# A change to a kernel

A Trainium2 kernel in raw Bass. Each change is traced through the code before it is run; then its result is given, and at the end why.

## The inputs

From the reference program:

~~~python
kernel_name = 'mk_decoder_postln_d1_seqx_r2_7bffa7'
~~~

The reference program's inputs, by name, type and shape:

~~~text
x: float32 [8, 512, 512]
ctx_1024: float32 [8, 512, 512]
mask_1_bf0: bool [1]
L0_attn_Wq: float32 [512, 512]
L0_attn_bq: float32 [512]
L0_attn_Wk: float32 [512, 512]
L0_attn_bk: float32 [512]
L0_attn_Wv: float32 [512, 512]
L0_attn_bv: float32 [512]
L0_attn_W0: float32 [512, 512]
L0_attn_b0: float32 [512]
L0_xattn_Wq: float32 [512, 512]
L0_xattn_Wk: float32 [512, 512]
L0_xattn_Wv: float32 [512, 512]
L0_xattn_Wo: float32 [512, 512]
L0_ffn_Win: float32 [512, 64]
L0_ffn_bin_: float32 [64]
L0_ffn_W1: float32 [64, 16]
L0_ffn_b1: float32 [64, 16]
L0_ffn_W2: float32 [64, 16]
L0_ffn_b2: float32 [64]
L0_ffn_Wout: float32 [64, 512]
L0_ffn_bout: float32 [512]
~~~

## The kernel

This version passes the check below. Parts that the changes do not touch are left out, as marked.

~~~python
from contextlib import ExitStack
import concourse.bass as bass
import numpy as np
from concourse import mybir
from concourse.alu_op_type import AluOpType as ALU
F32 = mybir.dt.float32
F32R = mybir.dt.float32r
ACT = mybir.ActivationFunctionType
AX = mybir.AxisListType
B, S, D = 8, 512, 512
H = 16
HD = D // H
P = 128
KT = D // P
QT = S // P
NGRP = 4
NC = 4
STEPS = NGRP * KT
LEAD = 6
EPS = 1e-5
M, INNER = 64, 16
FT = M * INNER // P
# ... lines 23 to 26 left out
        before, each = self.counts[name]
        return k if self.b is None else self.b * each + (before + k)
    def later(self, name, k, back):
        before, _ = self.counts[name]
# ... lines 31 to 35 left out
def attention_layer(nc, rope, source, second, resid, weights, out_dram, sums_dram, consts):
    wq_d, wk_d, wv_d, wo_d, bq_d, bk_d, bv_d, bo_d, table_d = weights
# ... lines 38 to 45 left out
    lead = []
    for s in range(LEAD):
        lead += max_slots(s)[:2] + ([("mt", 0)] if s == 4 else []) + max_slots(s)[2:]
    turn = [] if rope else [("turn", t) for t in range(QT)]
    att = []
    for n in range(STEPS):
        s = n + LEAD
        ms = max_slots(s) if s < H else []
        att += ms[:2] + ([("mt", (n + 2) // 4)] if n in (2, 6, 10) else []) + ms[2:]
    X0 = ring_order(turn + lead)
    X1 = ring_order(att + turn + lead)
    X2 = ring_order(att)
    nsplit = 4 if rope else 8
    COUNTS = {
# ... lines 60 to 66 stand in the diff
    with ctx:
        def sb(name, shape, dt=F32):
            return ctx.enter_context(nc.sbuf_tensor(("self_" if rope else "cross_") + name, shape, dt))
        def sem(name):
            return ctx.enter_context(nc.semaphore(("self_" if rope else "cross_") + name))
        Wh = [sb(f"w{n}_hi", [P, KT, D], F32R) for n in "qkv"]
        Wl = [sb(f"w{n}_lo", [P, KT, D], F32R) for n in "qkv"]
        Wo = sb("wo", [P, NGRP, D])
        qstk = sb("q_stack", [P, H, S], F32R)
        kstk = sb("k_stack", [P, H, S], F32R)
        xh = sb("x_hi", [P, KT, S], F32R)
        xl = sb("x_lo", [P, KT, S], F32R)
        O = sb("o", [P, NGRP, S])
        V = sb("v", [P, QT, D])
# ... lines 81 to 86 stand in the diff
        ssum = sb("ssum", [P, S])
        rsum = sb("rsum", [P, 16])
        rbc = sb("rbc", [P, S])
        bo = sb("bo", [P, D])
        ident = sb("ident", [P, P])
        ones = sb("ones", [P, 32])
# ... lines 93 to 98 stand in the diff
        st = sb("bn_stats", [P, 6])
        mv = sb("bn_mv", [P, 2, 2])
        lns = sb("ln_small", [P, 2, 4])
        G = [ctx.enter_context(nc.psum_tensor(f"{'self' if rope else 'cross'}_g{i}", [P, 512], F32)) for i in range(4)]
        X = [ctx.enter_context(nc.psum_tensor(f"{'self' if rope else 'cross'}_x{i}", [P, 512], F32)) for i in range(2)]
        OP = ctx.enter_context(nc.psum_tensor(f"{'self' if rope else 'cross'}_o_acc", [P, 512], F32))
        SP_ = ctx.enter_context(nc.psum_tensor(f"{'self' if rope else 'cross'}_s_acc", [P, 512], F32))
        def x_tile(at, k):
            return X[(k + (0 if at.b is None else len(X0))) % 2]
        w_in = [sem(f"w_in{i}") for i in range(3)]
        small_in, wo_in = sem("small_in"), sem("wo_in")
        w_hi, w_lo = sem("w_hi"), sem("w_lo")
        const_ready, bo_sum, bo_ready, bvb_ready, bvo_copied = (
# ... lines 112 to 122 stand in the diff
        o_full, o_copied, s_full, s_copied = sem("o_full"), sem("o_copied"), sem("s_full"), sem("s_copied")
        spread_in, recip_done, recip_out, rbc_in, o_ready = (
            sem("spread_in"), sem("recip_done"), sem("recip_out"), sem("rbc_in"), sem("o_ready"))
        res_in = [sem("res_in0"), sem("res_in1")]
# ... lines 127 to 133 stand in the diff
            for i, w in enumerate((wq_d, wk_d, wv_d)):
                sp.dma_start(prob[:, i], w).then_inc(w_in[i], 16)
                if i == 0:
# ... lines 137 to 142 stand in the diff
                sp.dma_start(bo[:, :], bo_d).then_inc(small_in, 16)
            sp.dma_start(Wo[:, :, :], wo_d).then_inc(wo_in, 16)
            def load_stage(at, b, t):
                if rope:
                    sp.wait_ge(x_split, at("split", max(t - 1, 0)))
                elif t < 2:
                    sp.wait_ge(x_full, at("x", 0))
                else:
# ... lines 151 to 159 stand in the diff
                parts = ((part_hi, part_hi, part_lo), (part_hi, part_lo, part_hi))[which]
                for a in range(NGRP):
                    for r, part in enumerate(parts):
                        sp.dma_start(dst[32 * r:32 * r + 32, 4 * a:4 * a + 4, :].bitcast(F32),
                                     part[32 * a:32 * a + 32]).then_inc(stack_in[a], 16)
            def max_rows(at, a, k):
                sp.wait_ge(negmax_ready, at("negmax", k))
                for r in range(2):
                    sp.dma_start(qstk[96 + r:97 + r, 4 * a:4 * a + 4, :].bitcast(F32),
                                 negm_hl[:, r, :].bitcast(F32)).then_inc(max_rows_in, 16)
            def spread(at, g):
                sp.wait_ge(s_copied, at("group", g + 1))
                sp.dma_start(rsum[:, :], ssum[0:P:32, :]).then_inc(spread_in, 16)
# ... lines 173 to 175 left out
            def recip_load(at, g):
# ... lines 177 to 179 left out
                src = bass.AP(sums_dram.tensor, g * NC * S, [[S, NC], [0, 32], [1, S]])
                sp.dma_start(rbc[:, :], src).then_inc(rbc_in, 16)
            def load_res(at, b, t):
                if t >= 2:
                    sp.wait_ge(y_out[t % 2], at("tile_dma", 16))
                sp.dma_start(res[:, t % 2], resid[b, t]).then_inc(res_in[t % 2], 16)
            def store(at, b, t):
                sp.wait_ge(ln_out, at("tile", t + 1))
                sp.dma_start(out_dram[b, t], res[:, t % 2]).then_inc(y_out[t % 2], 16)
# ... lines 189 to 195 left out
                recip_store(at, 0)
                recip_load(at, 0)
                spread(at, 1)
                max_rows(at, 3, 3)
                recip_store(at, 1)
                recip_load(at, 1)
                if not last:
                    for t in range(2, 4):
                        load_stage(at, b + 1, t)
                spread(at, 2)
                recip_store(at, 2)
                recip_load(at, 2)
            def project(at, b, first):
# ... lines 209 to 238 stand in the diff
                    load_res(at, b - 1, 3)
                max_rows(at, 0, 1 if first else NGRP)
                if not first:
                    store(at, b - 1, 2)
                    store(at, b - 1, 3)
                for t in range(2):
                    if not first:
                        sp.wait_ge(y_out[t], at("tile_dma", 32))
                    load_res(at, b, t)
            at = At(COUNTS)
            for t in range(2, 4):
                load_stage(at, 0, t)
            sp.wait_ge(w_lo, 3)
# ... lines 252 to 261 left out
            for t in range(2):
                store(at, b, t)
            for t in range(2, 4):
                load_res(at, b, t)
            for t in range(2, 4):
                store(at, b, t)
            for t in range(2):
                sp.wait_ge(y_out[t], at("tile_dma", 32))
        @block.gpsimd
        def _(pool):
            pool.memset(ident[:, :], 0.0).then_inc(const_ready, 1)
            pool.memset(ones[:, :], 1.0).then_inc(const_ready, 1)
            pool.memset(half[:, :], -0.5).then_inc(const_ready, 1)
            pool.memset(minus[:, :], -1.0).then_inc(const_ready, 1)
            pool.memset(eps[:, :], EPS).then_inc(const_ready, 1)
            pool.wait_ge(const_ready, 5)
            pool.memset(kstk[96:128, :, :].bitcast(F32), 1.0).then_inc(const_ready, 1)
# ... lines 279 to 289 stand in the diff
                if rope:
                    pool.tensor_tensor(sl, sl, bo[:, :], ALU.add).then_inc(bias_added, 1)
                    pool.wait_ge(bias_added, at("tile", t + 1))
                pool.wait_ge(g_evac, at("g", order[("out", t)] + 1))
                pool.tensor_tensor(sl, sl, rout[:, :], ALU.add).then_inc(r_added, 1)
            def ln_scalars(at, t):
                s, m = lns[:, t % 2], mv[:, t % 2]
                k = 4 * t
                pool.wait_ge(ln_stats, at("tile", t + 1))
                if t >= 2:
                    pool.wait_ge(ln_out, at("tile", t - 1))
                pool.tensor_tensor(s[:, 0:1], m[:, 1:2], eps[:, :], ALU.add).then_inc(ln_small, 1)
                pool.tensor_tensor(s[:, 1:2], m[:, 0:1], minus[:, :], ALU.mult).then_inc(ln_small, 1)
# ... lines 303 to 305 left out
                pool.tensor_tensor(s[:, 3:4], s[:, 1:2], s[:, 2:3], ALU.mult).then_inc(ln_small, 1)
            def attention(at):
                for g in range(NGRP):
                    for c in range(NC):
                        for kt in (0, 1):
                            pool.wait_ge(g_evac, at("g", G1[("score", KT * g + kt, c)] + 1))
                        if c == 0 and g > 0:
                            pool.wait_ge(s_full, at("group", g))
                        pool.tensor_tensor(acc[:, c], prob[:, (KT * g) % 3, c], prob[:, (KT * g + 1) % 3, c],
                                           ALU.add).then_inc(acc_added, 1)
                    for c in range(NC):
                        pool.wait_ge(g_evac, at("g", G1[("score", KT * g + 2, c)] + 1))
                        pool.wait_ge(acc_added, at("acc", 8 * g + c + 1))
                        pool.tensor_tensor(acc[:, c], acc[:, c], prob[:, (KT * g + 2) % 3, c],
                                           ALU.add).then_inc(acc_added, 1)
# ... lines 321 to 327 stand in the diff
                    ln_scalars(at, 0)
# ... lines 329 to 335 stand in the diff
                    add_res(at, 3, order)
                    ln_scalars(at, 3)
            def acc_free(at):
                if rope:
                    pool.wait_ge(unit_split, at("unit", 2 * KT))
                else:
                    pool.wait_ge(x_split, at("split", KT))
            if rope:
                pool.wait_ge(small_in, 64)
                pool.wait_ge(bvo_copied, 1)
                pool.tensor_tensor(bo[:, :], bo[:, :], rout[:, :], ALU.add).then_inc(bo_ready, 1)
                pool.wait_ge(bo_ready, 1)
            at = At(COUNTS)
# ... lines 349 to 356 left out
            attention(at)
            for t in range(QT):
                add_res(at, t, G2)
                ln_scalars(at, t)
        @block.scalar
        def _(act):
            for i in range(3):
                act.wait_ge(w_in[i], 16)
                act.activation(Wh[i][:, :, :], prob[:, i], ACT.Identity).then_inc(w_hi, 1)
            def wait_g(at, k):
                act.wait_ge(g_full, at("g", k + 1))
            def unit(at, u, k):
                wait_g(at, k)
# ... lines 370 to 376 stand in the diff
                act.activation(V[:, t], G[k % 4][:, :], ACT.Copy).then_inc(g_evac, 1)
            def rout_copy(at, t, k):
                wait_g(at, k)
                if t:
                    act.wait_ge(r_added, at("tile", t))
                act.activation(rout[:, :], G[k % 4][:, :], ACT.Copy).then_inc(g_evac, 1)
            def normalised(at, t):
                act.wait_ge(ln_small, at("ln_small", 4 * t + 4))
                act.activation(res[:, t % 2], res[:, t % 2], ACT.Identity, bias=lns[:, t % 2, 3:4],
                               scale=lns[:, t % 2, 2:3]).then_inc(ln_out, 1)
            def copy_o(at, g):
                act.wait_ge(o_full, at("group", g + 1))
                act.activation(O[:, g], OP[:, :], ACT.Copy).then_inc(o_copied, 1)
# ... lines 390 to 392 left out
                    act.wait_ge(spread_in, at("group_dma", 16 * g))
                act.activation(ssum[:, :], SP_[:, :], ACT.Copy).then_inc(s_copied, 1)
            def attention(at):
                for a in range(NGRP):
                    act.wait_ge(stack_in[a], at("stack", 0))
                for n in range(STEPS):
                    for c in range(NC):
                        k = G1[("score", n, c)]
                        wait_g(at, k)
                        if n >= 3:
                            if c == 0:
                                act.wait_ge(p_used, at("p_used", n - 2))
                            g, kt = divmod(n - 3, KT)
# ... lines 406 to 414 stand in the diff
                    copy_o(at, 3)
                    act.wait_ge(p_used, at("p_used", STEPS))
                    act.wait_ge(acc_added, at("acc", 2 * H))
                unit(at, 0, order[("q", 0)])
                if not first:
                    copy_s(at, 3)
                for u in range(1, KT):
                    unit(at, u, order[("q", u)])
                if not first:
                    for t in range(2):
                        rout_copy(at, t, order[("out", t)])
                    normalised(at, 0)
                for u in range(KT):
                    unit(at, KT + u, order[("k", u)])
                    if not first and u == 1:
                        normalised(at, 1)
                for t in range(QT):
                    values(at, t, order[("v", t)])
                if not first:
                    rout_copy(at, 2, order[("out", 2)])
                    rout_copy(at, 3, order[("out", 3)])
# ... lines 436 to 439 left out
            if rope:
# ... lines 441 to 444 left out
            if rope:
# ... lines 446 to 451 left out
            attention(at)
            copy_o(at, 3)
            copy_s(at, 3)
            for t in range(QT):
                rout_copy(at, t, G2[("out", t)])
                normalised(at, t)
        @block.vector
        def _(dve):
            seq = [0]
            def link(ins):
                ins.then_inc(dve_seq, 1)
                seq[0] += 1
                dve.wait_ge(dve_seq, seq[0])
# ... lines 465 to 470 stand in the diff
                if i == 0 and rope:
                    dve.wait_ge(small_in, 64)
                    dve.wait_ge(const_ready, 7)
                    for a in range(NGRP):
                        dve.tensor_scalar(O[:, a, 0:P], ident[:, :], 0.0, bv[:, a:a + 1],
                                          ALU.mult, ALU.add).then_inc(bvb_ready, 1)
            def split_self(at, t):
                dve.wait_ge(stage_in[t % 2], at("stage", 16 * (t // 2 + 1)))
                link(dve.tensor_copy(xh[:, t], stage[:, t % 2]))
                dve.tensor_tensor(xl[:, t], stage[:, t % 2], xh[:, t], ALU.subtract).then_inc(x_split, 1)
            def split_turned(at, t, k):
                dve.wait_ge(x_full, at("x", k + 1))
                src = x_tile(at, k)[:, :].rearrange("p (k t) -> p k t", k=KT)
                hi, lo = xh[:, :, P * t:P * t + P], xl[:, :, P * t:P * t + P]
                link(dve.tensor_copy(hi, src))
                dve.tensor_tensor(lo, src, hi, ALU.subtract).then_inc(x_done, 1)
            def split_context(at, t):
                if t == 0:
# ... lines 489 to 507 stand in the diff
            def reduce(at, k, s, qt):
                a, c = divmod(s, NC)
                dve.wait_ge(x_full, at("x", k + 1))
                dve.reduce_max(mx[:, a % 2, 4 * c + qt:4 * c + qt + 1], x_tile(at, k)[:, :], AX.X).then_inc(x_done, 1)
            def negate(at, k, n):
                dve.wait_ge(x_full, at("x", k + 1))
                if at.later("max_rows", 32 * (n - 1), 0) or n > 1:
                    dve.wait_ge(max_rows_in, at("max_rows", 32 * (n - 1)))
                dve.tensor_scalar(negm[:, :], x_tile(at, k)[0:16, 0:P], -1.0, None, ALU.mult).then_inc(x_done, 1)
                dve.wait_ge(x_done, at("x", k + 1))
                link(dve.tensor_copy(negm_hl[:, 0], negm[:, :]))
                dve.tensor_tensor(negm_hl[:, 1], negm[:, :], negm_hl[:, 0], ALU.subtract).then_inc(negmax_ready, 1)
            def recip(at, g):
                dve.wait_ge(spread_in, at("group_dma", 16 * (g + 1)))
                dve.reciprocal(rsum[:, :], rsum[:, :]).then_inc(recip_done, 1)
            def scale_o(at, g):
                dve.wait_ge(rbc_in, at("group_dma", 16 * (g + 1)))
                dve.wait_ge(o_copied, at("group", g + 1))
                dve.tensor_tensor(O[:, g], O[:, g], rbc[:, :], ALU.mult).then_inc(o_ready, 1)
            def stats(at, t):
# ... lines 528 to 530 left out
                link(dve.bn_stats(st[:, :], res[:, t % 2]))
                dve.bn_aggr(mv[:, t % 2], st[:, :]).then_inc(ln_stats, 1)
            def attention(at, last):
                order = X2 if last else X1
                for n in range(STEPS):
                    s = n + LEAD
                    for qt in range(QT):
                        if s < H:
                            reduce(at, order[("max", s, qt)], s, qt)
                        if qt == 1:
                            if n in (2, 6, 10):
                                negate(at, order[("mt", (n + 2) // 4)], (n + 2) // 4)
                            if n in (7, 11, 15):
                                recip(at, n // 4 - 1)
                            if n in (9, 13):
                                scale_o(at, n // 4 - 2)
                    if n in (11, 12, 13, 14) and not last:
                        t = n - 11
                        if rope:
                            split_self(at, t)
                        else:
# ... lines 552 to 573 stand in the diff
                        if s == 4 and qt == 1:
                            negate(at, xorder[("mt", 0)], 1 if first else NGRP)
                    if not first and s in (2, 4):
                        stats(at, 2 if s == 2 else 3)
            at = At(COUNTS)
            for t in range(4):
                if rope:
                    split_self(at, t)
                else:
                    split_turned(at, t, X0[("turn", t)])
            project(at, True, G0, X0)
            with dve.Fori(0, B - 1) as b:
                restart()
                at = At(COUNTS, b)
# ... lines 588 to 591 left out
            attention(at, True)
            recip(at, 3)
            scale_o(at, 3)
            for t in range(QT):
                stats(at, t)
        @block.tensor
        def _(pe):
            def g_bank(at, k):
                if at.later("g", k - 3, 0):
                    pe.wait_ge(g_evac, at("g", k - 3))
                return G[k % 4]
            def x_bank(at, k):
                if at.later("x", k - 1, 0):
                    pe.wait_ge(x_done, at("x", k - 1))
# ... lines 606 to 612 stand in the diff
                        last = pe.matmul(bank[:, :], w[:, kt, ms], x[:, kt, :], start=n == 0, stop=n == 3 * KT - 1)
                        n += 1
                last.then_inc(g_full, 1)
                return last
            def project_v(at, t, k):
                bank = g_bank(at, k)
                ts = slice(P * t, P * t + P)
                n = 0
                for kt in range(KT):
                    for x, w in ((xh, Wh[2]), (xh, Wl[2]), (xl, Wh[2])):
                        last = pe.matmul(bank[:, :], x[:, kt, ts], w[:, kt, :], start=n == 0, stop=n == 3 * KT - 1)
                        n += 1
                last.then_inc(g_full, 1)
            def out_part(at, t, a, k):
                bank = g_bank(at, k) if a == 0 else G[k % 4]
                last = pe.matmul(bank[:, :], O[:, a, P * t:P * t + P], Wo[:, a, :], start=a == 0, stop=a == NGRP - 1)
                if a == NGRP - 1:
# ... lines 630 to 638 left out
            def turn(at, t, k):
                bank = x_bank(at, k)
                pe.wait_ge(stage_in[t % 2], at("stage", 16 * (t // 2 + 1)))
                for kt in range(KT):
                    last = pe.transpose(bank[:, P * kt:P * kt + P], stage[:, t % 2, P * kt:P * kt + P], ident[:, :])
                last.then_inc(x_full, 1)
            def weighted(at, n):
                a, kt = divmod(n, KT)
                pe.wait_ge(g_evac, at("g", G1[("score", n, NC - 1)] + 1))
                if kt == 0:
                    if a:
                        pe.wait_ge(o_copied, at("group", a))
                for c in range(NC):
                    h = NC * c + a
                    last = pe.matmul(OP[32 * c:32 * c + 32, :], V[:, kt, HD * h:HD * h + HD], prob[:, n % 3, c],
                                     start=kt == 0, stop=kt == KT - 1, tile_position=(0, 32 * c))
                if kt < KT - 1:
                    last.then_inc(p_used, 1)
                    return
                last.then_inc(o_full, 1)
                if a:
                    pe.wait_ge(s_copied, at("group", a))
                for c in range(NC):
                    last = pe.matmul(SP_[32 * c:32 * c + 32, :], ones[:, :], prob[:, n % 3, c],
                                     start=True, stop=False, tile_position=(0, 32 * c))
                last.then_inc(p_used, 1)
            def sum_rest(at, g):
                pe.wait_ge(acc_added, at("acc", 8 * g + 8))
                for c in range(NC):
                    last = pe.matmul(SP_[32 * c:32 * c + 32, :], ones[:, :], acc[:, c],
                                     start=False, stop=True, tile_position=(0, 32 * c))
                last.then_inc(s_full, 1)
            def attention(at, last):
                order, xorder = (G2, X2) if last else (G1, X1)
                for n in range(STEPS):
                    a, kt = divmod(n, KT)
                    if kt == 0:
                        pe.wait_ge(max_rows_in, at("max_rows", 32 * a))
                    s = n + LEAD
                    for c in range(NC):
                        k = order[("score", n, c)]
                        bank = g_bank(at, k)
                        pe.matmul(bank[:, :], kstk[0:98, NC * a + c, P * kt:P * kt + P], qstk[0:98, NC * a + c, :],
# ... lines 682 to 692 stand in the diff
                        turn(at, n - 11, xorder[("turn", n - 11)])
                weighted(at, STEPS - 1)
            def project(at, first, order, xorder):
                if first:
                    pe.wait_ge(w_lo, 1)
                if rope:
                    pe.wait_ge(x_split, at("split", KT))
                else:
                    pe.wait_ge(x_done, at("x", xorder[("turn", QT - 1)] + 1))
                for u in range(KT):
                    last = project_t(at, 0, u, order[("q", u)])
                    if u == 0 and not first:
                        sum_rest(at, 3)
                if not first:
                    pe.wait_ge(o_ready, at("group", NGRP))
                    for t in range(2):
                        for a in range(NGRP):
                            out_part(at, t, a, order[("out", t)])
                if first:
                    pe.wait_ge(w_lo, 3)
# ... lines 713 to 719 stand in the diff
                    if s % NC == 0:
                        pe.wait_ge(stack_in[s // NC], at("stack", 96))
                    for qt in range(QT):
                        max_score(at, s, qt, xorder[("max", s, qt)])
                        if s == 4 and qt == 1:
                            max_turn(at, 0, xorder[("mt", 0)], xorder[("max", NC - 1, QT - 1)])
                        if not first and s < 4 and qt % 2:
                            t, a = 2 + s // 2, 2 * (s % 2) + qt // 2
                            out_part(at, t, a, order[("out", t)])
            at = At(COUNTS)
            pe.wait_ge(const_ready, 7)
            if rope:
                pe.wait_ge(bvb_ready, NGRP)
                pe.wait_ge(wo_in, 16)
                for a in range(NGRP):
                    last = pe.matmul(SP_[:, :], O[:, a, 0:P], Wo[:, a, :], start=a == 0, stop=a == NGRP - 1)
# ... lines 736 to 748 left out
            pe.wait_ge(o_ready, at("group", NGRP))
            for t in range(QT):
                for a in range(NGRP):
                    out_part(at, t, a, G2[("out", t)])
def feed_forward(nc, z, weights, out_dram, consts):
# ... lines 754 to 758 left out
    COUNTS = {"g": (0, len(G1)), "t": (QT, QT), "batch": (1, 1), "after": (0, 1), "half": (2, 2),
              "stage": (32, 32), "tile": (0, QT), "after16": (0, 16), "ln_small": (0, 4 * QT),
              "contract": (0, FT)}
    ctx = ExitStack()
    with ctx:
        def sb(name, shape, dt=F32):
            return ctx.enter_context(nc.sbuf_tensor("ffn_" + name, shape, dt))
        def sem(name):
            return ctx.enter_context(nc.semaphore("ffn_" + name))
# ... lines 768 to 775 left out
        w1c, b1c, w2c = sb("w1", [P, FT]), sb("b1", [P, FT]), sb("w2", [P, FT])
# ... lines 777 to 780 left out
        stage = sb("stage", [P, 2, D])
        zh, zl = sb("z_hi", [P, KT, S], F32R), sb("z_lo", [P, KT, S], F32R)
        s32, s_h, s_l = sb("s", [P, S]), sb("s_hi", [P, S], F32R), sb("s_lo", [P, S], F32R)
        hid = sb("hidden", [P, 4, S])
        g32, g_h, g_l = sb("g", [P, S]), sb("g_hi", [P, S], F32R), sb("g_lo", [P, S], F32R)
        res, rout = sb("res", [P, QT, D]), sb("rout", [P, 2, D])
        st, mv, lns = sb("bn_stats", [P, 6]), sb("bn_mv", [P, QT, 2]), sb("ln_small", [P, QT, 4])
        G = [ctx.enter_context(nc.psum_tensor(f"fg{i}", [P, 512], F32)) for i in range(4)]
        T = [ctx.enter_context(nc.psum_tensor(f"ft{i}", [P, 512], F32)) for i in range(2)]
        SP_ = ctx.enter_context(nc.psum_tensor("f_s", [P, 512], F32))
        GP = ctx.enter_context(nc.psum_tensor("f_g", [P, 512], F32))
        small_in, big_in, stage_in = sem("small_in"), sem("big_in"), [sem("stage_in0"), sem("stage_in1")]
        const_ready, weights_ready = sem("const_ready"), sem("weights_ready")
        g_full, g_evac, t_full, t_done = sem("g_full"), sem("g_evac"), sem("t_full"), sem("t_done")
        s_full, s_split, c_split = sem("s_full"), sem("s_split"), sem("c_split")
        contracted = sem("contracted")
        res_in, y_out = [sem(f"res_in{t}") for t in range(QT)], [sem(f"y_out{t}") for t in range(QT)]
        bias_added, r_added, ln_stats, ln_small, ln_out = (
            sem("bias_added"), sem("r_added"), sem("ln_stats"), sem("ln_small"), sem("ln_out"))
        dve_seq = sem("dve_seq")
        block = ctx.enter_context(nc.Block())
        @block.sync
        def _(sp):
            for t in range(2):
                sp.dma_start(stage[:, t], z[0, t]).then_inc(stage_in[t], 16)
# ... lines 806 to 812 left out
            def load_stage(at, b, t):
                sp.wait_ge(t_full, at("t", max(t - 1, 0)))
                sp.dma_start(stage[:, t % 2], z[b, t]).then_inc(stage_in[t % 2], 16)
# ... lines 816 to 835 left out
        def _(pool):
# ... lines 837 to 846 left out
            def batch(at):
# ... lines 848 to 850 left out
                for t in range(QT):
                    pool.wait_ge(bias_added, at("tile", t + 1))
                    pool.wait_ge(g_evac, at("g", G1[("out", t)] + 1))
# ... lines 854 to 857 left out
            def ln_scalars(at, t):
# ... lines 859 to 862 left out
                pool.tensor_tensor(s[:, 1:2], m[:, 0:1], minus[:, :], ALU.mult).then_inc(ln_small, 1)
# ... lines 864 to 866 left out
                pool.tensor_tensor(s[:, 3:4], s[:, 1:2], s[:, 2:3], ALU.mult).then_inc(ln_small, 1)
# ... lines 868 to 871 left out
        def _(act):
            act.wait_ge(small_in, 80)
            def batch(at):
                for f in range(FT):
# ... lines 876 to 879 left out
                    act.activation(hid[:, f % 4], G[k % 4][:, :], ACT.Relu, bias=b1c[:, f:f + 1],
                                   scale=w1c[:, f:f + 1]).then_inc(g_evac, 1)
                for t in range(QT):
# ... lines 883 to 886 left out
                    act.activation(rout[:, t % 2], G[k % 4][:, :], ACT.Copy).then_inc(g_evac, 1)
                for t in range(QT):
                    act.wait_ge(ln_small, at("ln_small", 4 * t + 4))
                    act.activation(res[:, t], res[:, t], ACT.Identity, bias=lns[:, t, 3:4],
# ... lines 891 to 895 left out
        def _(dve):
            seq = [0]
            def link(ins):
                ins.then_inc(dve_seq, 1)
                seq[0] += 1
                dve.wait_ge(dve_seq, seq[0])
            def restart():
                dve.sem_clear(dve_seq)
# ... lines 904 to 908 left out
            for f in range(FT):
                dve.tensor_scalar(w2b[:, f], block_mask[:, f], w2c[:, f:f + 1], None, ALU.mult).then_inc(weights_ready, 1)
# ... lines 911 to 914 left out
            def split(at):
                for t in range(QT):
                    dve.wait_ge(t_full, at("t", t + 1))
                    src = T[t % 2][:, :].rearrange("p (k t) -> p k t", k=KT)
                    hi, lo = zh[:, :, P * t:P * t + P], zl[:, :, P * t:P * t + P]
                    link(dve.tensor_copy(hi, src))
                    dve.tensor_tensor(lo, src, hi, ALU.subtract).then_inc(t_done, 1)
            def units(at):
                dve.wait_ge(s_full, at("batch", 1))
                link(dve.tensor_scalar(s32[:, :], SP_[:, :], b_in[:, 0:1], None, ALU.add))
                link(dve.tensor_copy(s_h[:, :], s32[:, :]))
                dve.tensor_tensor(s_l[:, :], s32[:, :], s_h[:, :], ALU.subtract).then_inc(s_split, 1)
            def contraction(at):
                dve.wait_ge(contracted, at("contract", FT))
                link(dve.tensor_scalar(g32[:, :], GP[:, :], b_g[:, 0:1], None, ALU.add))
                link(dve.tensor_copy(g_h[:, :], g32[:, :]))
                dve.tensor_tensor(g_l[:, :], g32[:, :], g_h[:, :], ALU.subtract).then_inc(c_split, 1)
            def stats(at):
                for t in range(QT):
# ... lines 934 to 936 left out
                    link(dve.bn_stats(st[:, :], res[:, t]))
                    dve.bn_aggr(mv[:, t], st[:, :]).then_inc(ln_stats, 1)
            at = At(COUNTS)
            split(at)
            units(at)
            with dve.Fori(0, B - 1) as b:
# ... lines 943 to 945 left out
                split(at)
# ... lines 947 to 953 left out
        def _(pe):
            pe.wait_ge(const_ready, 7)
            def turn(at):
                for t in range(QT):
                    pe.wait_ge(stage_in[t % 2], at("stage", 16 * (t // 2 + 1)))
                    if t >= 2 or at.b is not None:
                        pe.wait_ge(t_done, at("t", t - 1))
                    for kt in range(KT):
                        last = pe.transpose(T[t % 2][:, P * kt:P * kt + P], stage[:, t % 2, P * kt:P * kt + P],
# ... lines 963 to 972 left out
            def contract(at, f):
                pe.wait_ge(g_evac, at("g", G1[("inner", f)] + 1))
# ... lines 975 to 977 left out
            def inner(at):
                pe.wait_ge(s_split, at("batch", 0))
                for f in range(FT):
                    k = G1[("inner", f)]
                    if k >= 4:
                        pe.wait_ge(g_evac, at("g", k - 3))
# ... lines 984 to 991 left out
            def out(at):
                pe.wait_ge(c_split, at("after", 1))
                for t in range(QT):
                    k = G1[("out", t)]
                    pe.wait_ge(g_evac, at("g", k - 3))
                    ts = slice(P * t, P * t + P)
# ... lines 998 to 1004 left out
            with pe.Fori(0, B - 1) as b:
# ... lines 1006 to 1010 left out
                pe.wait_ge(g_evac, at("g", len(G1)))
# ... lines 1012 to 1014 left out
def program(nc, t):
    scratch = {n: nc.dram_tensor(n, (B, QT, P, D), F32, kind="Internal").ap() for n in ("y_scratch", "z_scratch")}
    sums = nc.dram_tensor("sums_scratch", (NGRP, NC, S), F32, kind="Internal").ap()
# ... lines 1018 to 1028 left out
def rotary_table():
    f = np.float32
    inv = f(1.0) / np.power(f(10000.0), np.arange(0, D, 2, dtype=f) / f(D), dtype=f)
    ang = (inv[:, None] * np.arange(S, dtype=f)[None, :]).astype(f)
    cos, sin = np.repeat(np.cos(ang), 2, 0), np.repeat(np.sin(ang), 2, 0)
    sin[0::2] *= f(-1.0)
    return np.ascontiguousarray(np.stack([cos, sin], 1).reshape(KT, P, 2, S).astype(f))
def spread_and_blocks():
    unit = (np.arange(FT)[:, None] * P + np.arange(P)[None, :]) // INNER
    spread = (np.arange(P)[:, None, None] % M == unit[None]).astype(np.float32)
    blocks = (unit.T[:, :, None] == np.arange(M)[None, None]).astype(np.float32)
    return np.ascontiguousarray(spread), np.ascontiguousarray(blocks)
def kernel(**inputs):
# ... lines 1042 to 1046 left out
    def grouped(w):
        return np.ascontiguousarray(w.reshape(NC, NGRP, HD, -1).transpose(0, 2, 1, 3).reshape(P, NGRP, -1))
# ... lines 1049 to 1051 left out
    arrays = {
        "x": a["x"].reshape(B, QT, P, D),
        "xT": np.ascontiguousarray(a["x"].transpose(0, 2, 1)).reshape(B, KT, P, S),
        "ctxT": np.ascontiguousarray(a["ctx_1024"].transpose(0, 2, 1).reshape(B, KT, P, S).transpose(0, 2, 1, 3)),
# ... lines 1056 to 1073 left out
    return r.results[0]["out"].reshape(B, S, D)
~~~

## The check

Each version is built for the chip and then run in the instruction-level simulator with its race detector on. The run must end, and the outputs must be finite and agree with the reference within bounds. A version can fail by a data race, a semaphore race, a deadlock, NaN or inf, wrong values, a read of memory that it has not written, or a refusal by the build. The simulator fills memory that was never written with NaN and refuses most reads of bytes that still belong to an earlier tile.

## Change 1, to the kernel above

~~~diff
--- before.py
+++ after.py
@@ -60,7 +60,7 @@
         "g": (len(G0), len(G1)), "x": (len(X0), len(X1)), "p_used": (0, STEPS), "acc": (0, 2 * H),
         "group": (0, NGRP), "group_dma": (0, 16 * NGRP), "negmax": (1, NGRP), "max_rows": (32, 32 * NGRP),
         "stack": (96, 96), "split": (KT, KT), "unit": (2 * KT, 2 * KT),
-        "stage": (32, 32), "table": (64, 64), "ctx": (16, 16), "tile": (0, QT), "tile_dma": (0, 32),
+        "stage": (32, 32), "table0": (48, 48), "table1": (16, 16), "ctx": (16, 16), "tile": (0, QT), "tile_dma": (0, 32),
         "ln_small": (0, 4 * QT),
     }
     ctx = ExitStack()
@@ -81,6 +81,7 @@
         prob = sb("prob", [P, 3, NC, S])
         part_hi, part_lo, work = prob[:, 0], prob[:, 1], prob[:, 2]
         acc = sb("acc", [P, NC, S])
+        table0 = sb("table0", [P, 2, S]) if rope else None
         stage = sb("stage", [P, 2, S])
         res = sb("res", [P, 2, D])
         rout = sb("rout", [P, D])
@@ -93,6 +94,7 @@
         half, minus, eps = sb("neg_half", [P, 1]), sb("minus_one", [P, 1]), sb("eps", [P, 1])
         bqk = sb("bqk", [P, 2, KT])
         bv = sb("bv", [P, NGRP])
+        pause = sb("pause", [P, 2])
         mx = sb("mx", [P, 2, 16])
         negm = sb("negm", [16, P])
         negm_hl = sb("negm_hl", [16, 2, P], F32R)
@@ -112,11 +114,12 @@
             sem("const_ready"), sem("bo_sum"), sem("bo_ready"), sem("bvb_ready"), sem("bvo_copied"))
         stage_in = [sem("stage_in0"), sem("stage_in1")]
         table_in = [sem("table_in0"), sem("table_in1")]
+        table0_in = sem("table0_in")
         ctx_in = sem("ctx_in")
         x_split = sem("x_split")
         g_full, g_evac = sem("g_full"), sem("g_evac")
         x_full, x_done = sem("x_full"), sem("x_done")
-        swapped, sin_done, unit_split = sem("swapped"), sem("sin_done"), sem("unit_split")
+        swapped, cos_done, sin_done, unit_split = sem("swapped"), sem("cos_done"), sem("sin_done"), sem("unit_split")
         stack_in = [sem(f"stack_in{a}") for a in range(NGRP)]
         negmax_ready, max_rows_in = sem("negmax_ready"), sem("max_rows_in")
         p_used, acc_added = sem("p_used"), sem("acc_added")
@@ -127,7 +130,23 @@
         y_out = [sem("y_out0"), sem("y_out1")]
         bias_added, r_added, ln_stats, ln_small, ln_out = (
             sem("bias_added"), sem("r_added"), sem("ln_stats"), sem("ln_small"), sem("ln_out"))
-        dve_seq = sem("dve_seq")
+        pause_set, dve_seq = sem("pause_set"), sem("dve_seq")
+        def row_tile(u):
+            return u if u < KT else (KT - u % KT) % KT
+        def table_slot(u):
+            return {1: 0, 3: 0, 2: 1}[row_tile(u)]
+        def table(u):
+            if row_tile(u) == 0:
+                return table0
+            slot = table_slot(u)
+            return acc[:, 2 * slot:2 * slot + 2]
+        def wait_table(eng, at, u):
+            if row_tile(u) == 0:
+                eng.wait_ge(table0_in, 16)
+            else:
+                n = {1: 1, 3: 2, 5: 2, 7: 3, 2: 1, 6: 1}[u]
+                name = ("table0", "table1")[table_slot(u)]
+                eng.wait_ge(table_in[table_slot(u)], at(name, 16 * n))
         block = ctx.enter_context(nc.Block())
         @block.sync
         def _(sp):
@@ -137,6 +156,7 @@
                     for t in range(2):
                         sp.dma_start(stage[:, t], source[0, t]).then_inc(stage_in[t], 16)
             if rope:
+                sp.dma_start(table0[:, :, :], table_d[0]).then_inc(table0_in, 16)
                 sp.dma_start(bqk[:, 0], bq_d).then_inc(small_in, 16)
                 sp.dma_start(bqk[:, 1], bk_d).then_inc(small_in, 16)
                 sp.dma_start(bv[:, :], bv_d).then_inc(small_in, 16)
@@ -151,9 +171,10 @@
                     sp.wait_ge(x_full, at("x", (X0 if at.b is None else X1)[("turn", t - 2)] + 1))
                 sp.dma_start(stage[:, t % 2], source[b, t]).then_inc(stage_in[t % 2], 16)
             def load_table(at, u):
-                if u >= 2:
-                    sp.wait_ge(unit_split, at("unit", u - 1))
-                sp.dma_start(acc[:, 2 * (u % 2):2 * (u % 2) + 2], table_d[u % KT]).then_inc(table_in[u % 2], 16)
+                if u >= 3:
+                    sp.wait_ge(unit_split, at("unit", 2 if u == 3 else 6))
+                slot = table_slot(u)
+                sp.dma_start(acc[:, 2 * slot:2 * slot + 2], table_d[row_tile(u)]).then_inc(table_in[slot], 16)
             def stacks(at, which):
                 sp.wait_ge(unit_split, at("unit", KT * (which + 1)))
                 dst = (qstk, kstk)[which]
@@ -209,30 +230,22 @@
                 if not first:
                     sp.wait_ge(s_full, at("group", NGRP))
                 if rope:
-                    load_table(at, 0)
                     load_table(at, 1)
+                    load_table(at, 2)
                 else:
                     sp.dma_start(acc[:, :, :], second[b]).then_inc(ctx_in, 16)
                 if not first:
                     spread(at, 3)
-                if rope:
-                    load_table(at, 2)
-                if not first:
                     recip_store(at, 3)
                     recip_load(at, 3)
                 if rope:
                     load_table(at, 3)
                 stacks(at, 0)
-                if rope:
-                    load_table(at, 4)
-                    load_table(at, 5)
-                    load_table(at, 6)
                 if not first:
                     store(at, b - 1, 0)
+                    store(at, b - 1, 1)
                 if rope:
                     load_table(at, 7)
-                if not first:
-                    store(at, b - 1, 1)
                 stacks(at, 1)
                 if not first:
                     load_res(at, b - 1, 2)
@@ -279,11 +292,16 @@
             pool.wait_ge(const_ready, 6)
             pool.affine_select(out=ident[:, :], in_=ident[:, :], compare_op=ALU.not_equal, fill=1.0,
                                base=0, pattern=[[-1, P]], channel_multiplier=1).then_inc(const_ready, 1)
-            def unit_sin(at, u):
+            def unit_products(at, u, k):
+                if u == KT:
+                    for a in range(NGRP):
+                        pool.wait_ge(stack_in[a], at("stack", 48))
+                wait_table(pool, at, u)
+                pool.wait_ge(g_evac, at("g", k + 1))
+                w, w2 = work[:, 2 * (u % 2)], work[:, 2 * (u % 2) + 1]
+                pool.tensor_tensor(part_lo[:, row_tile(u)], w, table(u)[:, 0], ALU.mult).then_inc(cos_done, 1)
                 pool.wait_ge(swapped, at("unit", u + 1))
-                pool.wait_ge(table_in[u % 2], at("table", 16 * (u // 2 + 1)))
-                w = work[:, 2 * (u % 2) + 1]
-                pool.tensor_tensor(w, w, acc[:, 2 * (u % 2) + 1], ALU.mult).then_inc(sin_done, 1)
+                pool.tensor_tensor(w2, w2, table(u)[:, 1], ALU.mult).then_inc(sin_done, 1)
             def add_res(at, t, order):
                 sl = res[:, t % 2]
                 pool.wait_ge(res_in[t % 2], at("tile_dma", 16 * (t // 2 + 1)))
@@ -321,7 +339,7 @@
             def project(at, first, order):
                 if rope:
                     for u in range(KT):
-                        unit_sin(at, u)
+                        unit_products(at, u, order[("q", u)])
                 if not first:
                     for t in range(2):
                         add_res(at, t, order)
@@ -329,7 +347,7 @@
                     ln_scalars(at, 1)
                 if rope:
                     for u in range(KT, 2 * KT):
-                        unit_sin(at, u)
+                        unit_products(at, u, order[("k", u - KT)])
                 if not first:
                     add_res(at, 2, order)
                     ln_scalars(at, 2)
@@ -370,7 +388,7 @@
                 if u >= 2:
                     act.wait_ge(unit_split, at("unit", u - 1))
                 dst = work[:, 2 * (u % 2)]
-                bias = bqk[:, u // KT, u % KT:u % KT + 1] if rope else 0.0
+                bias = bqk[:, u // KT, row_tile(u):row_tile(u) + 1] if rope else 0.0
                 act.activation(dst, G[k % 4][:, :], ACT.Identity, bias=bias).then_inc(g_evac, 1)
             def values(at, t, k):
                 wait_g(at, k)
@@ -406,9 +424,9 @@
                             if kt < 3:
                                 act.wait_ge(acc_added, at("acc", 8 * g + (4 if kt == 2 else 0) + c + 1))
                         act.activation(prob[:, n % 3, c], G[k % 4][:, :], ACT.Exp, scale=SCALE).then_inc(g_evac, 1)
-                        if c == 0 and n % KT == 1 and n > 4:
+                        if c == 3 and n % KT == 0 and n > 0:
                             copy_o(at, n // KT - 1)
-                        if c == 0 and n % KT == 2 and n > 4:
+                        if c == 1 and n % KT == 2 and n > 4:
                             copy_s(at, n // KT - 1)
             def project(at, first, order):
                 if not first:
@@ -465,6 +483,9 @@
             def restart():
                 dve.sem_clear(dve_seq)
                 seq[0] = 0
+            if rope:
+                dve.memset(pause[:, :], 0.0).then_inc(pause_set, 1)
+                dve.wait_ge(pause_set, 1)
             for i in range(3):
                 dve.wait_ge(w_hi, i + 1)
                 dve.tensor_tensor(Wl[i][:, :, :], prob[:, i], Wh[i][:, :, :], ALU.subtract).then_inc(w_lo, 1)
@@ -489,19 +510,24 @@
                     dve.wait_ge(ctx_in, at("ctx", 16))
                 link(dve.tensor_copy(xh[:, t], acc[:, t]))
                 dve.tensor_tensor(xl[:, t], acc[:, t], xh[:, t], ALU.subtract).then_inc(x_split, 1)
-            def unit(at, u, k):
-                mt = u % KT
+            def swap(at, u, k):
+                if rope:
+                    dve.wait_ge(g_evac, at("g", k + 1))
+                    w, w2 = work[:, 2 * (u % 2)], work[:, 2 * (u % 2) + 1]
+                    dve.tensor_copy(pause[:, 1:2], pause[:, 0:1])
+                    dve.stream_shuffle(w2, w, [i ^ 1 for i in range(32)]).then_inc(swapped, 1)
+            def split(at, u, k):
+                mt = row_tile(u)
                 w, w2 = work[:, 2 * (u % 2)], work[:, 2 * (u % 2) + 1]
-                if u == KT:
-                    for a in range(NGRP):
-                        dve.wait_ge(stack_in[a], at("stack", 48))
-                dve.wait_ge(g_evac, at("g", k + 1))
                 if rope:
-                    dve.wait_ge(table_in[u % 2], at("table", 16 * (u // 2 + 1)))
-                    dve.tensor_tensor(part_lo[:, mt], w, acc[:, 2 * (u % 2)], ALU.mult)
-                    dve.stream_shuffle(w2, w, [i ^ 1 for i in range(32)]).then_inc(swapped, 1)
+                    dve.wait_ge(cos_done, at("unit", u + 1))
                     dve.wait_ge(sin_done, at("unit", u + 1))
                     link(dve.tensor_tensor(w, part_lo[:, mt], w2, ALU.add))
+                else:
+                    if u == KT:
+                        for a in range(NGRP):
+                            dve.wait_ge(stack_in[a], at("stack", 48))
+                    dve.wait_ge(g_evac, at("g", k + 1))
                 link(dve.tensor_copy(part_hi[:, mt].bitcast(F32R), w))
                 dve.tensor_tensor(part_lo[:, mt].bitcast(F32R), w, part_hi[:, mt].bitcast(F32R),
                                   ALU.subtract).then_inc(unit_split, 1)
@@ -552,22 +578,29 @@
                             split_turned(at, t, order[("turn", t)])
                 scale_o(at, 2)
             def project(at, first, order, xorder):
-                unit(at, 0, order[("q", 0)])
+                swap(at, 0, order[("q", 0)])
+                swap(at, 1, order[("q", 1)])
                 if not first:
                     recip(at, 3)
-                unit(at, 1, order[("q", 1)])
-                unit(at, 2, order[("q", 2)])
+                split(at, 0, order[("q", 0)])
+                swap(at, 2, order[("q", 2)])
+                split(at, 1, order[("q", 1)])
                 if not first:
                     scale_o(at, 3)
-                unit(at, 3, order[("q", 3)])
+                swap(at, 3, order[("q", 3)])
+                split(at, 2, order[("q", 2)])
+                split(at, 3, order[("q", 3)])
                 if not rope:
                     for t in range(KT):
                         split_context(at, t)
                 if not first:
                     stats(at, 0)
                     stats(at, 1)
-                for u in range(KT):
-                    unit(at, KT + u, order[("k", u)])
+                swap(at, KT, order[("k", 0)])
+                for u in range(1, KT):
+                    swap(at, KT + u, order[("k", u)])
+                    split(at, KT + u - 1, order[("k", u - 1)])
+                split(at, 2 * KT - 1, order[("k", KT - 1)])
                 for s in range(LEAD):
                     for qt in range(QT):
                         reduce(at, xorder[("max", s, qt)], s, qt)
@@ -606,7 +639,7 @@
                 return x_tile(at, k)
             def project_t(at, i, u, k):
                 bank = g_bank(at, k)
-                ms = slice(P * u, P * u + P)
+                ms = slice(P * row_tile(u), P * row_tile(u) + P)
                 n = 0
                 for kt in range(KT):
                     for w, x in ((Wh[i], xh), (Wh[i], xl), (Wl[i], xh)):
@@ -682,11 +715,11 @@
                                   start=True, stop=True).then_inc(g_full, 1)
                         if s < H:
                             max_score(at, s, c, xorder[("max", s, c)])
+                        if c == 1 and n > 0:
+                            weighted(at, n - 1)
                         if c == 1 and n in (2, 6, 10):
                             max_turn(at, (n + 2) // 4, xorder[("mt", (n + 2) // 4)],
                                      xorder[("max", n + LEAD - 1, QT - 1)])
-                    if n > 0:
-                        weighted(at, n - 1)
                     if n > 4 and n % KT == 1:
                         sum_rest(at, n // KT - 1)
                     if n in (11, 12, 13, 14) and not last and not rope:
@@ -713,7 +746,7 @@
                 if not rope:
                     pe.wait_ge(x_split, at("split", KT))
                 for u in range(KT):
-                    project_t(at, 1, u, order[("k", u)])
+                    project_t(at, 1, KT + u, order[("k", u)])
                 for t in range(QT):
                     project_v(at, t, order[("v", t)])
                 for s in range(LEAD):
~~~

### Trace

1. The diff in order.
- COUNTS: "table" (64,64) becomes "table0" (48,48) and "table1" (16,16).
- New SBUF: `table0` [P,2,S] when rope, `pause` [P,2]. New semaphores: `table0_in`, `cos_done`, `pause_set`.
- Helpers `row_tile`, `table_slot`, `table`, `wait_table`.
- SP: one preload of `table0`; `load_table` for u = 1, 2, 3, 7 only; `store(b-1,1)` moves ahead of `load_table(at, 7)`.
- Pool: `unit_products` takes over the cos product into `part_lo` and the `stack_in` wait.
- ACT: bias column by `row_tile`; `copy_o` to c==3 of n=4,8,12; `copy_s` from c==0 to c==1.
- DVE: `unit` split into `swap` and `split`, with a `pause` copy before the shuffle.
- PE: `project_t` slices by `row_tile`, k passed as KT+u; `weighted(n-1)` moves to c==1.

2. Does `table0` fit? Bytes per partition: Wh and Wl 49152, prob 24576, qstk and kstk 65536; Wo, xh, xl, O, V, acc 49152; stage, res 8192; rout, ssum, rbc, bo 8192. That is 204800. Ident 512, ones 128, rsum 64, negm 512, negm_hl 1024, mx 128 and the small tiles about 140 give about 207308. Adding 4096 gives about 211404. The Trainium skill puts usable space near 208 KiB, about 212,800 bytes. About 1,400 remain, enough even if a dozen small tiles round up to 32 bytes.

3. Row order. `row_tile` gives 0,1,2,3 for u=0..3 and 0,3,2,1 for u=4..7. `project_t(at, 1, KT + u, ...)` slices weight columns by it, the ACT bias column uses it, `part_hi[:, mt]` and `part_lo` use it, and the table row uses it. One permutation everywhere, in the cross layer too, so the stacks receive the right rows.

4. Table counts. Slot 0 is loaded for u=1 (row 1), u=3 (row 3), u=7 (row 1): 48 a batch. Slot 1 is loaded once for u=2: 16. The waits n = {1:1, 3:2, 5:2, 7:3} and {2:1, 6:1} fit. Unit 5 reuses row 3, unit 6 reuses row 2. Overwrites: `load_table(3)` waits for unit_split 2, and `split(1)` waits on `cos_done` and `sin_done` of unit 1, so row 1 has been read. `load_table(7)` waits for 6, so unit 5 is through with row 3. No two loads of one slot are in flight together. Next batch's loads follow `s_full`, after the acc reads.

5. Can Pool write `part_lo` (prob[:,1]) too early? In a later batch, ACT `unit(0)` comes after `p_used` STEPS and `acc_added` 2H; Pool waits on that unit's `g_evac`, so it inherits both. In the first batch prob[:,1] holds raw weights; DVE's Wl loop precedes `split_self`, PE waits on `x_split`, then g_full and g_evac lead to Pool. ACT's write of prob[:,2] also needs the Wl loop to be done.
For k, Pool waits on all four `stack_in` at 48 before unit 4. DVE's `split` lost that wait under rope, but it waits on `cos_done` of unit 4, raised after it. The cross branch keeps its own wait.

6. Work buffers. DVE order is swap 0, swap 1, split 0, swap 2, split 1, swap 3, split 2, split 3, swap 4, swap 5, split 4, swap 6, split 5, swap 7, split 6, split 7. Each swap(u) comes after split(u-2), whose add over w2 is linked. ACT's `unit(u)` waits on unit_split u-1, so w is free. The add writes w in place: the Pool read of w ended by `cos_done`, and the shuffle's read ended because `sin_done` follows `swapped`.

7. Does the project phase deadlock? DVE's swap 1 precedes `recip(at, 3)`: ACT's unit 1 follows `copy_s(3)`, which needs `sum_rest(3)`, issued by PE after q0. SP `spread(3)` follows. `recip_store(3)` needs recip, issued before split 0. `load_table(3)` needs splits 0 and 1, which need tables 0 and 1, already sent. `scale_o(3)` needs `recip_load(3)`, which stands before `load_table(3)`.
`store(b-1,1)` needs `normalised(1)`, after ACT units 4 and 5, needing splits up to 4 units and Pool's `ln_scalars(1)`, which precedes unit 4. None requires `load_table(7)`. Unit 4's products require `stacks(0)`, already issued ahead of both stores. No cycle.

8. Cross layer: `swap` does nothing, so recip(3) now runs before split 0. `spread(3)` needs only ACT unit 0 and copy_s; unit_split is first awaited by ACT at unit 2. Free of a cycle.

9. Attention. PE at n=4: scores c0, c1, `weighted(3)`, c2, c3. ACT `copy_o(0)` after exp(4,3) needs `o_full` 1, already issued. At n=5 `weighted(4)` waits `o_copied` 1; exp(4,3)'s score was issued in n=4. At n=6 `copy_s(0)` waits `s_full` 1 from `sum_rest(0)` at the end of n=5. `weighted(7)` at n=8 waits `s_copied` 1. The last `copy_o(2)` is at n=12 after `weighted(11)`. Does exp(n,0) still see p_used n-2? weighted(n-3) is issued in trip n-2, so yes. `max_turn` at n=2 now follows `weighted(1)`, which waits only for exp(1,3); no dependence on that max turn.

10. PSUM: OP is rewritten at kt==0 only past `o_copied`; SP_ starts past `s_copied` and is read past `s_full`. O[:,0] copied at n=4 follows `o_full`, raised in PE order after the previous batch's `out_part` reads. The earlier copy is covered.

11. New operands. Pool's products are all SBUF fp32. `pause[:, 0:1]` is set by a memset and awaited through `pause_set`. Could repeated copies to `pause[:, 1:2]` be a race? Swap 0 and swap 1 write the same column with no completion wait between. Both are on VectorE, whose queue is strict FIFO, and the skill's DRAIN account starts the next op when the pipe empties; its stale case is a read after a write, and column 1 is never read. The values are equal also. The strictness of the detector on same-engine overwrites is a residual doubt.

12. Semaphore counts: `cos_done`, `sin_done`, `swapped` each rise 8 a batch, matching "unit"; `table0_in` reaches 16 once and stays. Each has one incrementing queue.

13. Forecast: no fault found on the printed lines. The riskiest new access is Pool's write of `part_lo` for the k units over data that the q stack DMAs read; `pool.wait_ge(stack_in[a], at("stack", 48))` closes it. Remaining risk is the tight SBUF total and the unsynchronised `pause` overwrite. The version should pass.

Verdict before the run: it passes the check (chance of passing: 80 in 100).

### Result

The version failed with a data race.

~~~text
RaceCondition: Single-core race (core 0)
WRITE(self_pause) without proper synchronization with prior op WRITE(self_pause) which is DVE instruction #17, but this WRITE is only synchronized with DVE instructions through #16.
Prior Instruction I-1813 : DVE TensorCopy wait:S[self_g_evac]>=1 out=[dt.float32@self_pause_set+1:[[2, 128], [1, 1]]] in=[dt.float32@self_pause_set:[[2, 128], [1, 1]]] 
Current Instruction I-1816 : DVE TensorCopy wait:S[self_g_evac]>=2 out=[dt.float32@self_pause_set+1:[[2, 128], [1, 1]]] in=[dt.float32@self_pause_set:[[2, 128], [1, 1]]] 
~~~

## Trying a fix

The message names two DVE writes to column 1 of `pause`: the earlier, I-1813, waits for `g_evac` 1 and is DVE instruction #17; the current, I-1816, waits for 2. These are swap 0 and swap 1. The count agrees: one memset, three `Wl` subtracts, four `bvb_ready` writes and eight `split_self` instructions make 16. PE's wait for `x_split` KT carries #16 through `g_full` and `g_evac`; ACT's unit 1 waits for nothing later from DVE. So #17's completion is never awaited before the second write. The added `dve.tensor_copy(pause[:, 1:2], pause[:, 0:1])` in `swap` set it off. Step 11 saw the overlap but let queue order cover it. A repair can await each copy's completion. `link` does so at the one line that every swap shares; separate columns would still collide across batches.

~~~diff
--- before.py
+++ after.py
@@ -515,5 +515,5 @@
                     dve.wait_ge(g_evac, at("g", k + 1))
                     w, w2 = work[:, 2 * (u % 2)], work[:, 2 * (u % 2) + 1]
-                    dve.tensor_copy(pause[:, 1:2], pause[:, 0:1])
+                    link(dve.tensor_copy(pause[:, 1:2], pause[:, 0:1]))
                     dve.stream_shuffle(w2, w, [i ^ 1 for i in range(32)]).then_inc(swapped, 1)
             def split(at, u, k):
~~~

Each pause copy now raises `dve_seq`, and DVE awaits that count before its shuffle, so the next swap's write, also in a later batch, follows a completed one. The copy remains between the `g_evac` wait and the shuffle. No space is added. `link` counts the extra increments and `restart` clears them in the loop, and the wait depends only on DVE itself, so no cycle arises. A fault hidden behind this early message, or the tight SBUF total, remains the main risk. Chance of passing: 87 in 100.

The patched version passed the check.

The run confirms that `link` on the `pause` copy cures the race and exposes no second one; the patched version was not run on a chip. The cause's "separate columns would still collide across batches" is false: the `link` waits in the later `split` calls would order those writes. Only swaps 0 and 1, and 4 and 5, lack such a wait between them, so the patch also waits where none was needed, before each shuffle included.

## Why change 1 failed

The message shows the rule: issue order on VectorE does not order two overlapping writes; a completion wait or an explicit drain must. Before the change there was no `pause`, and each `unit` under rope passed two `link` waits before the next began. `project` now puts two swaps side by side with no such wait.

On a chip this pair would likely do no harm: both copies write the same zero from `pause[:, 0:1]`, and no printed line reads column 1. The checker objects to the order, whatever the values. Not run on a chip.

The trace in hindsight. Step 11 found the exact pair and then excused it, leaving only a residual doubt: "Both are on VectorE, whose queue is strict FIFO". It took FIFO issue and the DRAIN for completion order. The Trainium skill's VectorE page calls the DRAIN a start-to-start gap and "not a data-visibility fence", and its measured stale reads show that queue order alone does not protect a read after a write on one engine; for two writes the evidence is the message itself. "The values are equal also" is no defence against a race check, which goes by accesses.

The printed code showed the convention: `link` waits for a DVE instruction to complete, and `split_self` and `split_turned` use it. The new copy had neither `link` nor `then_inc`.

Step 13 then left the unsynchronised `pause` overwrite as a remaining risk. Step 12's "rise 8 a batch" is right for its three semaphores, but it did not ask which new instruction raises none.

To carry over. When a change adds a repeated VectorE write to the same bytes of a scratch tile in raw Bass, find a wait or an explicit drain of VectorE between each write and the next that covers the earlier one's completion, directly or through a later instruction or another engine; queue order, equal values or an unread result do not satisfy the race check.
